# A change to a kernel

A Trainium2 kernel in raw Bass. Each change is traced through the code before it is run; then its result is given, and at the end why.

## The inputs

From the reference program:

~~~python
kernel_name = 'mk_cond_resid_d4_seqx_r4_03d825'
~~~

The reference program's inputs, by name, type and shape:

~~~text
x: float32 [64, 64, 512]
itok_B_1_198: int32 [64]
itok_B_0_7: int32 [64]
itok_B_0_6: int32 [64]
itok_B_0_3: int32 [64]
L0_cond_weights: float32 [200, 64, 64]
L1_cond_weights: float32 [8, 64, 64]
L2_cond_W: float32 [512, 512]
L2_cond_A: float32 [8, 16, 512]
L2_cond_Bm: float32 [8, 512, 16]
L2_cond_scalings: float32 [8]
L3_cond_W_base: float32 [512, 512]
L3_cond_Wt: float32 [512, 512]
L3_cond_A: float32 [4, 16, 512]
L3_cond_B_w: float32 [4, 512, 16]
L3_cond_Wp: float32 [512, 512]
L3_cond_scaling: float32 [4]
~~~

## The kernel

This version passes the check below.

~~~python
from contextlib import ExitStack
import concourse.bass as bass
from concourse import mybir
F32 = mybir.dt.float32
F32R = mybir.dt.float32r
I32 = mybir.dt.int32
ALU = mybir.AluOpType
ACT = mybir.ActivationFunctionType
ET = mybir.EngineType
NP = 32
KC = 4
NX = 4
NS = 4
NTA = 4
NV = 8
NM = 4
NY = 4
NO = 3
NU = 2
WARM = 4
QB = 4
NQ = NP // QB
CL_POOL = (1, 3)
A3T, B2T, B3T, A2T = 0, 256, 768, 1024
WA_COLS = 1536
ID, MB, MK, SC2, SC3, I2 = 0, 128, 130, 134, 135, 136
CC_COLS = 200
VROWS = 576
RG = 4
def build(nc, xT, wa, cc, w2, wbt, wt, wpt, w0t, w1, ivec, ireg, out):
    vd = nc.dram_tensor("v_table", (2 * VROWS, 512), F32).ap()
    vdr = vd.rearrange("(h r) n -> r h n", h=2)
    with ExitStack() as ctx:
        def sb(name, shape, dt=F32):
            return ctx.enter_context(nc.sbuf_tensor(name, shape, dt))
        def sem(name):
            return ctx.enter_context(nc.semaphore(name))
        X = sb("X", [128, NX, 2, KC, 128])
        XS = sb("XS", [128, NS, KC, 256], F32R)
        FH = sb("FH", [128, KC, 512], F32R)
        FL = sb("FL", [128, KC, 512], F32R)
        TA2 = sb("TA2", [128, 8, 8, 16], F32R)
        TE = sb("TE", [128, 4, 8, 16], F32R)
        TAP = sb("TAP", [128, NTA, 8, 64], F32R)
        VP = sb("VP", [128, NV, 512], F32R)
        G3S = VP[:, :, :].rearrange("p (k h) n -> p k h n", h=2)
        W0G = sb("W0G", [128, 2 * QB, 64])
        BD0 = sb("BD0", [128, 2 * QB, 128])
        BD1 = sb("BD1", [128, 2 * QB, 128])
        W1I = sb("W1I", [128, 8, 64])
        MS = sb("MS", [128, NM, 2, 128], F32R)
        YS = sb("YS", [128, NY, 2, 512], F32R)
        W2S = YS
        OUT = sb("OUT", [128, NO, 2, 512])
        WPT = OUT[:, 0:2, :, :].rearrange("p a b n -> p (a b) n")
        B2S = sb("B2S", [128, KC, 2, 128], F32R)
        B3S = sb("B3S", [128, KC, 2, 64], F32R)
        CU = sb("CU", [128, NU, 256])
        DU = sb("DU", [128, NU, 256])
        UU = sb("UU", [128, NU, 128])
        US = sb("US", [128, NU, 2, 128], F32R)
        WA = sb("WA", [128, WA_COLS])
        CC = sb("CC", [128, CC_COLS])
        W2 = sb("W2", [128, KC, 512])
        G3 = sb("G3", [128, KC, 512])
        WT = sb("WT", [128, KC, 512])
        T = WT
        W1R = sb("W1R", [128, 8, 64])
        PT = sb("PT", [128, KC, 2, 64])
        PTS = sb("PTS", [128, KC, 2, 64], F32R)
        HB = sb("HB", [128, 128], F32R)
        BPM = sb("BPM", [128, 4, 128], F32R)
        T3 = sb("T3", [128, 2, 512])
        BC = T3[:, 0, :]
        V3T = sb("V3T", [128, 2, 512], F32R)
        V2U = sb("V2U", [128, 512])
        WPS = sb("WPS", [128, KC, 2, 512], F32R)
        VTS = WPS
        IV = sb("IV", [128, 98], I32)
        IX = sb("IX", [128, 64], I32)
        IR = sb("IR", [1, 192], I32)
        bank = {n: ctx.enter_context(nc.psum_tensor(n, [128, 512], F32))
                for n in ("Y0", "Y1", "Y2", "Z0", "Z1", "U0", "U1", "M")}
        FB = [bank[n] for n in ("Y0", "Y1", "Z0", "Z1")]
        V2B, PB, V3B, BPB = bank["Y2"], bank["U0"], bank["U1"], bank["M"]
        CB = [bank[n] for n in ("U0", "U1", "M", "Y2")]
        BASEB, BTB = bank["U0"], bank["U1"]
        LASTB = [bank[f"Y{(NP - 3) % 3}"], bank[f"Y{(NP - 2) % 3}"]]
        def yb(i):
            return bank[f"Y{i % 3}"]
        def zb(i):
            return bank[f"Z{i % 2}"]
        def ub(i):
            return bank[f"U{i % 2}"]
        def f32(ap):
            return ap.bitcast(F32)
        def wa_k(at, n, k):
            return WA[:, at + n * k:at + n * (k + 1)]
        def ta2(h):
            return TA2[:, :, :, :].rearrange("p a (k h) r -> p h k a r", h=2)[:, h]
        def te(h):
            return TE[:, :, :, :].rearrange("p e (k h) r -> p h k e r", h=2)[:, h]
        def columns(h):
            return slice(256 * h, 256 * h + 256)
        sc2, sc3 = CC[:, SC2:SC2 + 1], CC[:, SC3:SC3 + 1]
        a2v = WA[:, A2T:A2T + 512].rearrange("p (k a r) -> p k a r", k=KC, a=8)
        b2v = WA[:, B2T:B2T + 512].rearrange("p (k n) -> p k n", k=KC)
        b3v = WA[:, B3T:B3T + 256].rearrange("p (k n) -> p k n", k=KC)
        ptb = PB[:, 0:256].rearrange("p (k n) -> p k n", k=KC)
        btb = BTB[:, 0:256].rearrange("p (k e r) -> p k e r", k=KC, e=4)
        dma_ir, dma_iv, dma_cc, dma_wa, dma_a2t, dma_w1, dma_vt = (
            sem(f"dma_{n}") for n in ("ir", "iv", "cc", "wa", "a2t", "w1", "vt"))
        dma_w2 = [sem(f"dma_w2_{k}") for k in range(KC)]
        dma_wbt = [sem(f"dma_wbt_{k}") for k in range(KC)]
        dma_wt = [sem(f"dma_wt_{k}") for k in range(KC)]
        dma_wpt = [sem(f"dma_wpt_{k}") for k in range(KC)]
        dma_x = [sem(f"dma_x{s}") for s in range(NX)]
        dma_out = [sem(f"dma_out{s}") for s in range(NO)]
        dma_v = [sem(f"dma_v{s}") for s in range(NV)]
        dma_w0 = [sem(f"dma_w0_{s}") for s in range(2)]
        pe_warm, pe_p, pe_v3, pe_bp, pe_v2, pe_c, pe_base, pe_f, pe_bt = (
            sem(f"pe_{n}") for n in ("warm", "p", "v3", "bp", "v2", "c", "base", "f", "bt"))
        pe_m, pe_lr1, pe_main, pe_lr2, pe_left, pe_last = (
            sem(f"pe_{n}") for n in ("m", "lr1", "main", "lr2", "left", "last"))
        act_w2h, act_g3h, act_b2h, act_b3h, act_wph, act_pt, act_v3x, act_bph, act_v3h = (
            sem(f"act_{n}") for n in ("w2h", "g3h", "b2h", "b3h", "wph", "pt", "v3x", "bph", "v3h"))
        act_a2h, act_v2u, act_ch, act_bc, act_fh, act_bth = (
            sem(f"act_{n}") for n in ("a2h", "v2u", "ch", "bc", "fh", "bth"))
        act_xh, act_mh, act_cu, act_uh, act_yh, act_out, act_last = (
            sem(f"act_{n}") for n in ("xh", "mh", "cu", "uh", "yh", "out", "last"))
        dve_zero, dve_g2, dve_g3, dve_g3h, dve_w2l, dve_g3l, dve_b2l, dve_b3l, dve_ix = (
            sem(f"dve_{n}") for n in ("zero", "g2", "g3", "g3h", "w2l", "g3l", "b2l", "b3l", "ix"))
        dve_wpl, dve_ptl, dve_v3a, dve_bpl, dve_bpm, dve_v3l, dve_a2l, dve_t, dve_cl = (
            sem(f"dve_{n}") for n in ("wpl", "ptl", "v3a", "bpl", "bpm", "v3l", "a2l", "t", "cl"))
        dve_fl, dve_btl, dve_w1i = (sem(f"dve_{n}") for n in ("fl", "btl", "w1i"))
        dve_xl, dve_tap, dve_ml, dve_du, dve_uu, dve_ul, dve_yl, dve_out = (
            sem(f"dve_{n}") for n in ("xl", "tap", "ml", "du", "uu", "ul", "yl", "out"))
        pool_zero, pool_cl, pool_bd = (sem(f"pool_{n}") for n in ("zero", "cl", "bd"))
        def wait_cl(eng, e):
            if e in CL_POOL:
                eng.wait_ge(pool_cl, CL_POOL.index(e) + 1)
            else:
                eng.wait_ge(dve_cl, e + 1 - sum(j < e for j in CL_POOL))
        def wait_out_slot(eng, g):
            if g >= NO:
                eng.wait_ge(dma_out[g % NO], 16 * (g // NO))
        def table_rows(eng_t, off, count, most):
            return nc.values_load_multi_w_load_instructions(
                IR[0:1, off:off + count], engines=[eng_t], min_val=0, max_val=most,
                skip_runtime_bounds_check_because="rows of the adapter tables, by the reference")[1]
        block = ctx.enter_context(nc.Block())
        @block.sync
        def _(sp):
            def load_x(g):
                if g >= NX:
                    sp.wait_ge(dve_xl, 2 * (g - NX) + 2)
                sp.dma_start(X[:, g % NX, :, :, :], xT[g]).then_inc(dma_x[g % NX], 16)
            def load_w2(k):
                sp.dma_start(W2[:, k, :], w2[:, k, :]).then_inc(dma_w2[k], 16)
            def load_g3(k):
                sp.dma_start(G3[:, k, :], wbt[:, k, :]).then_inc(dma_wbt[k], 16)
            sp.dma_start(CC[:, :], cc).then_inc(dma_cc, 16)
            load_w2(0)
            load_w2(1)
            load_g3(1)
            sp.dma_start(WA[:, 0:A2T], wa[:, 0:A2T]).then_inc(dma_wa, 16)
            for k in range(KC):
                sp.dma_start(WT[:, k, :], wt[:, k, :]).then_inc(dma_wt[k], 16)
            for k in range(KC):
                sp.dma_start(WPT[:, k, :], wpt[:, k, :]).then_inc(dma_wpt[k], 16)
            for k in range(2, KC):
                load_g3(k)
                load_w2(k)
            sp.dma_start(WA[:, A2T:WA_COLS], wa[:, A2T:WA_COLS]).then_inc(dma_a2t, 16)
            load_x(0)
            for h in range(2):
                sp.dma_start(W1R[64 * h:64 * h + 64, :, :], w1).then_inc(dma_w1, 16)
            load_x(1)
            sp.wait_ge(dve_v3l, 1)
            sp.dma_start(vdr[512:576], f32(V3T[0:64, :, :])).then_inc(dma_vt, 16)
            for e in range(4):
                wait_cl(sp, e)
                sp.dma_start(vdr[128 * e:128 * e + 128], f32(VTS[:, e, :, :])).then_inc(dma_vt, 16)
            for g in range(2, NX):
                load_x(g)
            for g in range(NP // 2 - 2):
                if g + NX < NP // 2:
                    load_x(g + NX)
                sp.wait_ge(act_out, 2 * g + 2)
                sp.dma_start(out[256 * g:256 * g + 256, :].rearrange("(j p) n -> p j n", p=128),
                             OUT[:, g % NO, :, :]).then_inc(dma_out[g % NO], 16)
            for i in range(NP - 4, NP - 2):
                sp.wait_ge(act_out, i + 1)
                sp.dma_start(out[128 * i:128 * i + 128, :], OUT[:, (i // 2) % NO, i % 2, :]
                             ).then_inc(dma_out[(i // 2) % NO], 16)
            i, slot = NP - 2, (NP // 2 - 1) % NO
            sp.wait_ge(dve_out, 1)
            sp.dma_start(out[128 * i:128 * i + 128, :], OUT[:, slot, 0, :]).then_inc(dma_out[slot], 16)
            i = NP - 1
            for h in range(2):
                sp.wait_ge(act_last, h + 1)
                sp.dma_start(out[128 * i:128 * i + 128, columns(h)], OUT[:, slot, 1, columns(h)]
                             ).then_inc(dma_out[slot], 16)
            for s in range(NO):
                parts = [2 if g == NP // 2 - 2 else 3 if g == NP // 2 - 1 else 1 for g in range(s, NP // 2, NO)]
                sp.wait_ge(dma_out[s], 16 * sum(parts))
        @block.tensor
        def _(pe):
            pe.wait_ge(dve_zero, 1)
            z = UU[:, :, :].rearrange("p a n -> p (a n)")
            for n in range(WARM):
                pe.matmul(V2B[:, 0:256], UU[:, 0, :], z, start=True, stop=True)
            pe.matmul(V2B[:, 0:128], UU[:, 0, :], z[:, 0:128], start=True, stop=True).then_inc(pe_warm, 1)
            def f_terms(k, l, r, c):
                return pe.matmul(FB[c][:, :], W2S[:, k, l, 128 * c:128 * c + 128], G3S[:, k, r, :],
                                 start=(k + l + r == 0), stop=(k == KC - 1 and r == 1))
            def f_high(k):
                if k == 0:
                    pe.wait_ge(dve_g3h, 1)
                else:
                    pe.wait_ge(act_g3h, k)
                    pe.wait_ge(act_w2h, k + 2)
                for c in (1, 2, 3, 0):
                    if k == 0 and c < 2:
                        pe.wait_ge(act_w2h, 2 - c)
                    f_terms(k, 0, 0, c)
            def f_low2(k):
                pe.wait_ge(dve_w2l, k + 1)
                for c in range(KC):
                    f_terms(k, 1, 0, c)
            def f_low3(k):
                pe.wait_ge(dve_g3l, k + 1)
                for c in range(KC):
                    f_terms(k, 0, 1, c)
            def v2(k):
                pe.wait_ge(dve_g3l, k + 1)
                for l, r in ((0, 0), (0, 1), (1, 0)):
                    last = pe.matmul(V2B[:, :], B2S[:, k, l, :], G3S[:, k, r, :],
                                     start=(k + l + r == 0), stop=(k == KC - 1 and l == 1))
                return last
            f_high(0)
            f_low3(0)
            f_low2(0)
            f_high(1)
            f_low2(1)
            f_low3(1)
            pe.wait_ge(dma_wa, 16)
            for c in range(KC):
                for k in range(KC):
                    if c == 0:
                        pe.wait_ge(dma_wt[k], 16)
                    last = pe.matmul(ptb[:, c, :], WT[:, k, 128 * c:128 * c + 128], wa_k(A3T, 64, k),
                                     start=(k == 0), stop=(k == KC - 1))
            last.then_inc(pe_p, 1)
            pe.wait_ge(dve_b3l, 1)
            for k in range(KC):
                pe.wait_ge(dve_wpl, k + 1)
                for r in range(2):
                    last = pe.matmul(V3B[:, :], B3S[:, k, :, :].rearrange("p h n -> p (h n)"), WPS[:, k, r, :],
                                     start=(k + r == 0), stop=(k + r == KC))
            last.then_inc(pe_v3, 1)
            pe.wait_ge(act_pt, 2)
            for k in range(KC):
                last = pe.matmul(BPB[:, 0:128], PT[:, k, :, :].rearrange("p o n -> p (o n)"), wa_k(B2T, 128, k),
                                 start=(k == 0), stop=(k == KC - 1))
            last.then_inc(pe_bp, 1)
            pe.wait_ge(dve_b2l, 1)
            pe.wait_ge(pe_warm, 1)
            for k in range(KC):
                last = v2(k)
            last.then_inc(pe_v2, 1)
            f_high(2)
            f_low2(2)
            f_low3(2)
            pe.wait_ge(dve_bpm, 1)
            pe.wait_ge(dve_v3l, 1)
            for e in range(4):
                if e == 3:
                    pe.wait_ge(act_v2u, 1)
                pe.matmul(CB[e][:, :], BPM[:, e, :], V3T[:, 0, :], start=True, stop=False)
                pe.matmul(CB[e][:, :], BPM[:, e, :], V3T[:, 1, :], start=False, stop=True).then_inc(pe_c, 1)
            pe.wait_ge(dve_ptl, 1)
            pe.wait_ge(dve_w2l, KC)
            pe.wait_ge(dve_t, 1)
            for k in range(KC):
                for r in range(2):
                    last = pe.matmul(BASEB[:, :], PTS[:, k, :, :].rearrange("p h n -> p (h n)"), W2S[:, k, r, :],
                                     start=(k + r == 0), stop=(k + r == KC))
            last.then_inc(pe_base, 1)
            for c in range(KC):
                f_terms(KC - 1, 0, 0, c)
                f_terms(KC - 1, 1, 0, c)
                f_terms(KC - 1, 0, 1, c).then_inc(pe_f, 1)
            pe.wait_ge(act_bc, 1)
            pe.wait_ge(dve_t, 2)
            for c in range(KC):
                last = pe.matmul(BTB[:, 64 * c:64 * c + 64], BC[:, 128 * c:128 * c + 128], CC[:, I2:I2 + 64],
                                 start=True, stop=True)
            last.then_inc(pe_bt, 1)
            def main(i):
                pe.wait_ge(dve_xl, i + 1)
                if i == 2:
                    pe.wait_ge(dve_t, 4)
                elif i >= 3:
                    pe.wait_ge(dve_yl, i - 2)
                for k in range(KC):
                    if i == 0:
                        pe.wait_ge(dve_fl, k + 1)
                    hi, lo = XS[:, i % NS, k, 0:128], XS[:, i % NS, k, 128:256]
                    pe.matmul(yb(i)[:, :], hi, FH[:, k, :], start=(k == 0), stop=False)
                    pe.matmul(yb(i)[:, :], hi, FL[:, k, :], start=False, stop=False)
                    last = pe.matmul(yb(i)[:, :], lo, FH[:, k, :], start=False, stop=False)
                last.then_inc(pe_main, 1)
            def m(i):
                pe.wait_ge(pool_bd, i // QB + 1)
                if i == 0:
                    pe.wait_ge(dve_t, 3)
                else:
                    pe.wait_ge(dve_ml, i)
                s = i % (2 * QB)
                pe.matmul(bank["M"][:, 0:128], BD0[:, s, :], BD1[:, s, :], start=True, stop=True).then_inc(pe_m, 1)
            def lr1(i):
                pe.wait_ge(dve_xl, i + 1)
                pe.wait_ge(dve_tap, i + 1)
                if i >= 2:
                    pe.wait_ge(dve_du, i - 1)
                for k in range(KC):
                    last = pe.matmul(ub(i)[:, 0:256],
                                     TAP[:, i % NTA, 2 * k:2 * k + 2, :].rearrange("p h n -> p (h n)"),
                                     XS[:, i % NS, k, :], start=(k == 0), stop=(k == KC - 1))
                last.then_inc(pe_lr1, 1)
            def lr2(i):
                pe.wait_ge(dve_ul, i + 1)
                pe.wait_ge(dma_v[i % NV], 16 * (i // NV + 1))
                pe.matmul(yb(i)[:, :], US[:, i % NU, 0, :], VP[:, i % NV, :], start=False, stop=False)
                pe.matmul(yb(i)[:, :], US[:, i % NU, 1, :], VP[:, i % NV, :], start=False, stop=True
                          ).then_inc(pe_lr2, 1)
            def left_terms(o, i, c):
                mh, ml = MS[:, i % NM, 0, :], MS[:, i % NM, 1, :]
                pe.matmul(o, mh, YS[:, i % NY, 0, c], start=True, stop=False)
                pe.matmul(o, mh, YS[:, i % NY, 1, c], start=False, stop=False)
                return pe.matmul(o, ml, YS[:, i % NY, 0, c], start=False, stop=True)
            def left(i):
                pe.wait_ge(dve_yl, i + 1)
                pe.wait_ge(dve_ml, i + 1)
                if i >= 2:
                    pe.wait_ge(act_out, i - 1)
                left_terms(zb(i)[:, :], i, slice(0, 512)).then_inc(pe_left, 1)
            main(0)
            m(0)
            main(1)
            lr1(0)
            lr1(1)
            main(2)
            lr2(0)
            lr2(1)
            lr1(2)
            m(1)
            lr1(3)
            left(0)
            for i in range(3, NP - 1):
                main(i)
                lr2(i - 1)
                lr1(i + 1)
                m(i - 1)
                left(i - 2)
            lr2(NP - 2)
            main(NP - 1)
            m(NP - 2)
            lr2(NP - 1)
            left(NP - 3)
            m(NP - 1)
            left(NP - 2)
            pe.wait_ge(dve_yl, NP)
            pe.wait_ge(dve_ml, NP)
            for h in range(2):
                left_terms(LASTB[h][:, 0:256], NP - 1, columns(h)).then_inc(pe_last, 1)
        @block.scalar
        def _(act):
            def copy(out_, in_):
                return act.activation(out_, in_, ACT.Copy)
            def xh(i):
                g = i // 2
                act.wait_ge(dma_x[g % NX], 16 * (g // NX + 1))
                if i >= NS:
                    act.wait_ge(pe_main, i - NS + 1)
                    act.wait_ge(pe_lr1, i - NS + 1)
                copy(XS[:, i % NS, :, 0:128], X[:, g % NX, i % 2, :, :]).then_inc(act_xh, 1)
            def cu(i):
                act.wait_ge(pe_lr1, i + 1)
                if i >= NU:
                    act.wait_ge(dve_du, i - NU + 1)
                copy(CU[0:64, i % NU, :], ub(i)[64:128, 0:256])
                copy(CU[64:128, i % NU, :], ub(i)[0:64, 0:256]).then_inc(act_cu, 1)
            def uh(i):
                act.wait_ge(dve_uu, i + 1)
                if i >= NU:
                    act.wait_ge(pe_lr2, i - NU + 1)
                for b in range(2):
                    c = slice(64 * b, 64 * b + 64)
                    last = act.activation(US[:, i % NU, 0, c], UU[:, i % NU, c], ACT.Copy,
                                          scale=CC[:, MB + b:MB + b + 1])
                last.then_inc(act_uh, 1)
            def mh(i):
                act.wait_ge(pe_m, i + 1)
                if i >= NM:
                    act.wait_ge(pe_left, i - NM + 1)
                copy(MS[:, i % NM, 0, :], bank["M"][:, 0:128]).then_inc(act_mh, 1)
            def yh(i):
                act.wait_ge(pe_lr2, i + 1)
                if i >= NY:
                    act.wait_ge(pe_left, i - NY + 1)
                copy(YS[:, i % NY, 0, :], yb(i)[:, :]).then_inc(act_yh, 1)
            def out_copy(i):
                act.wait_ge(pe_left, i + 1)
                wait_out_slot(act, i // 2)
                copy(OUT[:, (i // 2) % NO, i % 2, :], zb(i)[:, :]).then_inc(act_out, 1)
            def w2h(k):
                act.wait_ge(dve_g2, k + 1)
                copy(W2S[:, k, 0, :], W2[:, k, :]).then_inc(act_w2h, 1)
            def g3h(k):
                act.wait_ge(dve_g3, k + 1)
                copy(G3S[:, k, 0, :], G3[:, k, :]).then_inc(act_g3h, 1)
            def ch(e):
                act.wait_ge(dve_t, e + 1)
                copy(VTS[:, e, 0, :], T[:, e, :]).then_inc(act_ch, 1)
            def fh(c):
                act.wait_ge(pe_f, c + 1)
                copy(FH[:, c, :], FB[c][:, :]).then_inc(act_fh, 1)
            act.dma_start(G3[:, 0, :], wbt[:, 0, :]).then_inc(dma_wbt[0], 16)
            act.wait_ge(dma_w2[0], 16)
            copy(W2S[:, 0, 0, 128:512], W2[:, 0, 128:512]).then_inc(act_w2h, 1)
            act.wait_ge(dve_g2, 1)
            copy(W2S[:, 0, 0, 0:128], W2[:, 0, 0:128]).then_inc(act_w2h, 1)
            w2h(1)
            g3h(1)
            act.wait_ge(dma_wa, 16)
            copy(B2S[:, :, 0, :], b2v).then_inc(act_b2h, 1)
            copy(B3S[:, :, 0, :], b3v).then_inc(act_b3h, 1)
            for k in range(KC):
                act.wait_ge(dma_wpt[k], 16)
                copy(WPS[:, k, 0, :], WPT[:, k, :]).then_inc(act_wph, 1)
            g3h(2)
            act.wait_ge(pe_p, 1)
            copy(PTS[:, :, 0, :], ptb).then_inc(act_pt, 1)
            copy(PT[:, :, :, :], ptb.rearrange("p k (o n) -> p k o n", o=1).broadcast_to([128, KC, 2, 64])
                 ).then_inc(act_pt, 1)
            w2h(2)
            g3h(3)
            act.wait_ge(pe_v3, 1)
            copy(T3[0:64, 0, :], V3B[64:128, :])
            copy(T3[64:128, 0, :], V3B[0:64, :]).then_inc(act_v3x, 1)
            act.wait_ge(pe_bp, 1)
            copy(HB[:, :], BPB[:, 0:128]).then_inc(act_bph, 1)
            w2h(3)
            act.wait_ge(dma_cc, 16)
            act.wait_ge(dve_v3a, 1)
            act.activation(V3T[:, 0, :], T3[:, 1, :], ACT.Copy, scale=sc3).then_inc(act_v3h, 1)
            act.wait_ge(dma_a2t, 16)
            copy(ta2(0), a2v).then_inc(act_a2h, 1)
            act.wait_ge(pe_v2, 1)
            act.activation(V2U[:, :], V2B[:, :], ACT.Copy, scale=sc2).then_inc(act_v2u, 1)
            xh(0)
            ch(0)
            ch(1)
            ch(2)
            act.wait_ge(pe_base, 1)
            copy(BC[:, :], BASEB[:, :]).then_inc(act_bc, 1)
            ch(3)
            for c in range(KC):
                fh(c)
            act.wait_ge(pe_bt, 1)
            copy(te(0), btb).then_inc(act_bth, 1)
            xh(1)
            mh(0)
            xh(2)
            cu(0)
            cu(1)
            uh(0)
            uh(1)
            xh(3)
            yh(0)
            yh(1)
            cu(2)
            mh(1)
            uh(2)
            xh(4)
            xh(5)
            for i in range(3, NP):
                cu(i)
                if i > 3:
                    mh(i - 2)
                out_copy(i - 3)
                uh(i)
                if i + 3 < NP:
                    xh(i + 3)
                yh(i - 1)
            mh(NP - 2)
            yh(NP - 1)
            mh(NP - 1)
            out_copy(NP - 3)
            for h in range(2):
                act.wait_ge(pe_last, h + 1)
                wait_out_slot(act, NP // 2 - 1)
                copy(OUT[:, (NP // 2 - 1) % NO, 1, columns(h)], LASTB[h][:, 0:256]).then_inc(act_last, 1)
        @block.vector
        def _(dve):
            rows = {}
            def load_rows(g):
                a = table_rows(ET.DVE, 64 + 2 * RG * g, 2 * RG, 7)
                e = table_rows(ET.DVE, 128 + 2 * RG * g, 2 * RG, 3)
                for b in range(2 * RG):
                    rows[2 * RG * g + b] = (a[b], e[b])
            def minus(dst, src, high):
                return dve.tensor_tensor(dst, src, f32(high), ALU.subtract)
            def xl(i):
                dve.wait_ge(act_xh, i + 1)
                minus(XS[:, i % NS, :, 128:256], X[:, (i // 2) % NX, i % 2, :, :],
                      XS[:, i % NS, :, 0:128]).then_inc(dve_xl, 1)
            def tap(i):
                if i >= NTA:
                    dve.wait_ge(pe_lr1, i - NTA + 1)
                if i == 0:
                    dve.wait_ge(dve_btl, 1)
                    dve.wait_ge(dve_a2l, 1)
                for b in range(2):
                    a, e = rows[2 * i + b]
                    c = 32 * b
                    dve.tensor_copy(TAP[:, i % NTA, :, c:c + 16],
                                    TA2[:, bass.DynSlice(a, 1), :, :].rearrange("p o k r -> p (o k) r"))
                    last = dve.tensor_copy(TAP[:, i % NTA, :, c + 16:c + 32],
                                           TE[:, bass.DynSlice(e, 1), :, :].rearrange("p o k r -> p (o k) r"))
                last.then_inc(dve_tap, 1)
            def du(i):
                dve.wait_ge(act_cu, i + 1)
                if i >= NU:
                    dve.wait_ge(dve_uu, i - NU + 1)
                dve.tensor_tensor(DU[:, i % NU, :], ub(i)[:, 0:256], CU[:, i % NU, :], ALU.add).then_inc(dve_du, 1)
            def uu(i):
                dve.wait_ge(dve_du, i + 1)
                if i == 0:
                    dve.wait_ge(pe_warm, 1)
                if i >= NU:
                    dve.wait_ge(act_uh, i - NU + 1)
                    dve.wait_ge(dve_ul, i - NU + 1)
                d = DU[:, i % NU, :]
                dve.tensor_tensor(UU[:, i % NU, :], d[:, 0:128], d[:, 128:256], ALU.add).then_inc(dve_uu, 1)
            def ul(i):
                dve.wait_ge(act_uh, i + 1)
                for b in range(2):
                    c = slice(64 * b, 64 * b + 64)
                    last = dve.scalar_tensor_tensor(out=US[:, i % NU, 1, c], in0=UU[:, i % NU, c],
                                                    scalar=CC[:, MB + b:MB + b + 1],
                                                    in1=f32(US[:, i % NU, 0, c]), op0=ALU.mult, op1=ALU.subtract)
                last.then_inc(dve_ul, 1)
            def ml(i):
                dve.wait_ge(act_mh, i + 1)
                minus(MS[:, i % NM, 1, :], bank["M"][:, 0:128], MS[:, i % NM, 0, :]).then_inc(dve_ml, 1)
            def yl(i):
                dve.wait_ge(act_yh, i + 1)
                minus(YS[:, i % NY, 1, :], yb(i)[:, :], YS[:, i % NY, 0, :]).then_inc(dve_yl, 1)
            def g2(k):
                d = W2[:, k, 128 * k:128 * k + 128]
                dve.wait_ge(dma_w2[k], 16)
                dve.tensor_tensor(d, d, CC[:, ID:ID + 128], ALU.add).then_inc(dve_g2, 1)
            def g3(k):
                d = G3[:, k, 128 * k:128 * k + 128]
                dve.wait_ge(dma_wbt[k], 16)
                dve.tensor_tensor(d, d, CC[:, ID:ID + 128], ALU.add).then_inc(dve_g3, 1)
            def w2l(k):
                dve.wait_ge(act_w2h, k + 2)
                minus(W2S[:, k, 1, :], W2[:, k, :], W2S[:, k, 0, :]).then_inc(dve_w2l, 1)
            def g3l(k):
                if k == 0:
                    dve.wait_ge(dve_g3h, 1)
                else:
                    dve.wait_ge(act_g3h, k)
                minus(G3S[:, k, 1, :], G3[:, k, :], G3S[:, k, 0, :]).then_inc(dve_g3l, 1)
            def t(e):
                dve.wait_ge(pe_c, e + 1)
                if e == 0:
                    dve.wait_ge(act_v2u, 1)
                dve.scalar_tensor_tensor(out=T[:, e, :], in0=CB[e][:, :], scalar=sc2, in1=V2U[:, :],
                                         op0=ALU.mult, op1=ALU.add).then_inc(dve_t, 1)
            def cl(e):
                dve.wait_ge(act_ch, e + 1)
                minus(VTS[:, e, 1, :], T[:, e, :], VTS[:, e, 0, :]).then_inc(dve_cl, 1)
            def fl(c):
                dve.wait_ge(act_fh, c + 1)
                minus(FL[:, c, :], FB[c][:, :], FH[:, c, :]).then_inc(dve_fl, 1)
            dve.memset(UU[:, :, :], 0.0).then_inc(dve_zero, 1)
            dve.wait_ge(dma_cc, 16)
            g3(0)
            dve.wait_ge(dve_g3, 1)
            dve.tensor_copy(G3S[:, 0, 0, :], G3[:, 0, :]).then_inc(dve_g3h, 1)
            g2(0)
            g3l(0)
            w2l(0)
            g2(1)
            g3(1)
            w2l(1)
            g3l(1)
            dve.wait_ge(act_b2h, 1)
            minus(B2S[:, :, 1, :], b2v, B2S[:, :, 0, :]).then_inc(dve_b2l, 1)
            dve.wait_ge(act_b3h, 1)
            minus(B3S[:, :, 1, :], b3v, B3S[:, :, 0, :]).then_inc(dve_b3l, 1)
            dve.wait_ge(dma_iv, 16)
            dve.tensor_scalar(IX[:, 0:32], IV[:, 0:32], 64.0, None, ALU.mult)
            dve.tensor_scalar(IX[:, 32:64], IV[:, 32:64], 16.0, None, ALU.mult)
            dve.tensor_scalar(IV[:, 64:96], IV[:, 64:96], 128.0, None, ALU.mult).then_inc(dve_ix, 1)
            dve.wait_ge(dve_ix, 1)
            dve.tensor_tensor(IX[:, 0:32], IX[:, 0:32], IV[:, 96:97].broadcast_to([128, 32]), ALU.add
                              ).then_inc(dve_ix, 1)
            dve.tensor_tensor(IX[:, 32:64], IX[:, 32:64], IV[:, 64:96], ALU.add).then_inc(dve_ix, 1)
            dve.wait_ge(dve_ix, 3)
            dve.tensor_tensor(IX[:, 32:64], IX[:, 32:64], IV[:, 97:98].broadcast_to([128, 32]), ALU.add
                              ).then_inc(dve_ix, 1)
            for k in range(KC):
                dve.wait_ge(act_wph, k + 1)
                minus(WPS[:, k, 1, :], WPT[:, k, :], WPS[:, k, 0, :]).then_inc(dve_wpl, 1)
            g3(2)
            g2(2)
            g3l(2)
            dve.wait_ge(dma_ir, 16)
            load_rows(0)
            dve.wait_ge(act_pt, 2)
            minus(PTS[:, :, 1, :], PT[:, :, 0, :], PTS[:, :, 0, :]).then_inc(dve_ptl, 1)
            g3(3)
            w2l(2)
            g3l(3)
            g2(3)
            dve.wait_ge(act_v3x, 1)
            dve.tensor_tensor(T3[:, 1, :], V3B[:, :], T3[:, 0, :], ALU.add).then_inc(dve_v3a, 1)
            dve.wait_ge(act_bph, 1)
            minus(HB[64:128, :], BPB[64:128, 0:128], HB[64:128, :]).then_inc(dve_bpl, 1)
            dve.wait_ge(dve_bpl, 1)
            dve.tensor_tensor(BPM[:, :, :], f32(HB[:, :]).rearrange("p (o n) -> p o n", o=1).broadcast_to([128, 4, 128]),
                              CC[:, MK:MK + 4].rearrange("p (e o) -> p e o", o=1).broadcast_to([128, 4, 128]),
                              ALU.mult).then_inc(dve_bpm, 1)
            w2l(3)
            dve.wait_ge(act_v3h, 1)
            dve.scalar_tensor_tensor(out=V3T[:, 1, :], in0=T3[:, 1, :], scalar=sc3, in1=f32(V3T[:, 0, :]),
                                     op0=ALU.mult, op1=ALU.subtract).then_inc(dve_v3l, 1)
            dve.wait_ge(act_a2h, 1)
            minus(ta2(1), a2v, ta2(0)).then_inc(dve_a2l, 1)
            xl(0)
            dve.wait_ge(dma_w1, 32)
            dve.tensor_tensor(W1I[:, :, :], W1R[:, :, :],
                              CC[:, I2:I2 + 64].rearrange("p (o n) -> p o n", o=1).broadcast_to([128, 8, 64]),
                              ALU.add).then_inc(dve_w1i, 1)
            t(0)
            t(1)
            cl(0)
            t(2)
            t(3)
            fl(0)
            fl(1)
            cl(2)
            fl(2)
            fl(3)
            dve.wait_ge(act_bth, 1)
            minus(te(1), btb, te(0)).then_inc(dve_btl, 1)
            xl(1)
            tap(0)
            tap(1)
            xl(2)
            tap(2)
            ml(0)
            tap(3)
            du(0)
            uu(0)
            du(1)
            uu(1)
            ul(0)
            ul(1)
            xl(3)
            yl(0)
            yl(1)
            du(2)
            uu(2)
            ml(1)
            ul(2)
            load_rows(1)
            tap(4)
            xl(4)
            xl(5)
            for i in range(3, NP):
                du(i)
                uu(i)
                if i > 3:
                    ml(i - 2)
                ul(i)
                if i + 2 < NP:
                    if (i + 2) % RG == 0:
                        load_rows((i + 2) // RG)
                    tap(i + 2)
                if i + 3 < NP:
                    xl(i + 3)
                yl(i - 1)
            ml(NP - 2)
            yl(NP - 1)
            ml(NP - 1)
            i = NP - 2
            dve.wait_ge(pe_left, i + 1)
            wait_out_slot(dve, i // 2)
            dve.tensor_copy(OUT[:, (i // 2) % NO, 0, :], zb(i)[:, :]).then_inc(dve_out, 1)
        @block.gpsimd
        def _(pool):
            rows = {}
            def load_rows(g):
                for b, v in enumerate(table_rows(ET.Pool, 32 * g, 32, 7)):
                    rows[32 * g + b] = v
            def gather_w0(i):
                pool.indirect_dma_start(out=W0G[:, i % (2 * QB), :], out_offset=None, in_=w0t,
                                        in_offset=bass.IndirectOffsetOnAxis(ap=IX[:, i:i + 1], axis=0)
                                        ).then_inc(dma_w0[(i // QB) % 2], 16)
            def gather_v(i):
                if i >= NV:
                    pool.wait_ge(pe_lr2, i - NV + 1)
                pool.indirect_dma_start(out=f32(VP[:, i % NV, :]), out_offset=None, in_=vd,
                                        in_offset=bass.IndirectOffsetOnAxis(ap=IX[:, 32 + i:33 + i], axis=0)
                                        ).then_inc(dma_v[i % NV], 16)
            def diagonals(q):
                if q % 4 == 0:
                    pool.wait_ge(dma_ir, 16)
                    load_rows(q // 4)
                if q >= 2:
                    pool.wait_ge(pe_m, QB * (q - 1))
                for g in range(q, q + 1 if q < 2 else min(q + 2, NQ)):
                    pool.wait_ge(dma_w0[g % 2], 16 * QB * (g // 2 + 1))
                if q:
                    for i in range(0 if q == 1 else QB * (q - 1), QB * max(q, 2)):
                        pool.wait_ge(dma_v[i % NV], 16 * (i // NV + 1))
                for i in range(QB * q, QB * q + QB):
                    for b in range(2):
                        h = slice(64 * b, 64 * b + 64)
                        pool.tensor_copy(BD1[h, i % (2 * QB), h],
                                         W1I[h, bass.DynSlice(rows[2 * i + b], 1), :].rearrange("p o n -> p (o n)"))
                r = slice(QB * (q % 2), QB * (q % 2) + QB)
                for b in range(2):
                    h = slice(64 * b, 64 * b + 64)
                    last = pool.tensor_tensor(BD0[h, r, h], W0G[h, r, :],
                                              CC[h, 64 * b:64 * b + 64].rearrange("p (o n) -> p o n", o=1)
                                              .broadcast_to([64, QB, 64]), ALU.add)
                last.then_inc(pool_bd, 1)
            def cl(e):
                pool.wait_ge(act_ch, e + 1)
                pool.tensor_tensor(VTS[:, e, 1, :], T[:, e, :], f32(VTS[:, e, 0, :]), ALU.subtract).then_inc(pool_cl, 1)
            pool.dma_start(IR[:, :], ireg).then_inc(dma_ir, 16)
            pool.dma_start(IV[:, :], ivec).then_inc(dma_iv, 16)
            pool.memset(BD0[:, :, :], 0.0)
            pool.memset(BD1[:, :, :], 0.0).then_inc(pool_zero, 1)
            pool.wait_ge(dve_ix, 4)
            for i in range(QB):
                gather_w0(i)
            pool.wait_ge(pool_zero, 1)
            pool.wait_ge(dma_cc, 16)
            pool.wait_ge(dve_w1i, 1)
            diagonals(0)
            pool.wait_ge(pool_bd, 1)
            for e in CL_POOL:
                cl(e)
            for i in range(QB, 2 * QB):
                gather_w0(i)
            pool.wait_ge(dma_vt, 16 * 5)
            pool.wait_ge(pe_f, KC)
            for i in range(NV):
                gather_v(i)
            diagonals(1)
            pool.wait_ge(pool_bd, 2)
            for i in range(2 * QB, 3 * QB):
                gather_w0(i)
            for q in range(1, NQ):
                if q > 1:
                    pool.wait_ge(pool_bd, q + 1)
                    for i in range(QB * q, QB * q + QB):
                        gather_v(i)
                if q + 2 < NQ:
                    for i in range(QB * (q + 2), QB * (q + 3)):
                        gather_w0(i)
                if q < NQ - 1:
                    diagonals(q + 1)
def kernel(x, itok_B_1_198, itok_B_0_7, itok_B_0_6, itok_B_0_3, L0_cond_weights, L1_cond_weights,
           L2_cond_W, L2_cond_A, L2_cond_Bm, L2_cond_scalings, L3_cond_W_base, L3_cond_Wt, L3_cond_A,
           L3_cond_B_w, L3_cond_Wp, L3_cond_scaling):
    import numpy as np
    import concourse.bacc as bacc
    from concourse.bass_utils import run_bass_kernel_spmd
    f = lambda a: np.asarray(a)
    x = f(x)
    i0, i1, ia, ie = (f(a) for a in (itok_B_1_198, itok_B_0_7, itok_B_0_6, itok_B_0_3))
    def chunks(m):
        n = m.shape[1]
        return m.reshape(4, 128, n).transpose(1, 0, 2).reshape(128, 4 * n)
    a2, b2, a3, b3 = f(L2_cond_A), f(L2_cond_Bm), f(L3_cond_A), f(L3_cond_B_w)
    wa = np.concatenate([
        chunks(a3.transpose(2, 0, 1).reshape(512, 64)),
        chunks(b2.transpose(1, 0, 2).reshape(512, 128)),
        chunks(b3.transpose(1, 0, 2).reshape(512, 64)),
        chunks(a2.transpose(2, 0, 1).reshape(512, 128))], axis=1)
    p = np.arange(128)
    masks = ((p // 32) % 2)[:, None] == np.arange(2)[None, :]
    mk = ((p // 16) % 4)[:, None] == np.arange(4)[None, :]
    sc2 = np.repeat(f(L2_cond_scalings), 16)[:, None]
    sc3 = np.concatenate([np.repeat(f(L3_cond_scaling), 16)] * 2)[:, None]
    eye = np.eye(64, dtype=np.float32)
    cc = np.concatenate([np.eye(128, dtype=np.float32), masks.astype(np.float32), mk.astype(np.float32),
                         sc2, sc3, np.concatenate([eye, eye])], axis=1)
    xT = x.reshape(4096, 512).T.reshape(4, 128, 16, 2, 128).transpose(2, 1, 3, 0, 4)
    layer = (p // 16) % 2
    icon = np.stack([p % 64, (p // 64) * VROWS + layer * 512 + p % 16], axis=1).astype(np.int32)
    two, zero = (np.repeat(v.reshape(32, 2).T, 16, axis=0).reshape(2, 16, 32) for v in (ie, np.zeros_like(ie)))
    one = np.repeat(ia.reshape(32, 2).T, 16, axis=0).reshape(2, 16, 32)
    ivec = np.concatenate([
        np.repeat(i0.reshape(32, 2).T, 64, axis=0),
        np.concatenate([np.stack([one, two], axis=1).reshape(64, 32)] * 2),
        np.concatenate([np.stack([two, zero], axis=1).reshape(64, 32)] * 2),
        icon], axis=1)
    ireg = np.concatenate([i1, ia, ie])[None, :]
    arrays = {
        "xT": xT, "wa": wa, "cc": cc,
        "w2": chunks(f(L2_cond_W)), "wbt": chunks(f(L3_cond_W_base).T),
        "wt": chunks(f(L3_cond_Wt)), "wpt": chunks(f(L3_cond_Wp).T),
        "w0t": f(L0_cond_weights).transpose(0, 2, 1).reshape(12800, 64),
        "w1": f(L1_cond_weights).transpose(1, 0, 2),
        "ivec": ivec, "ireg": ireg,
    }
    arrays = {n: np.ascontiguousarray(a) for n, a in arrays.items()}
    nc = bacc.Bacc("TRN2", target_bir_lowering=False, num_devices=1)
    ap = {n: nc.dram_tensor(n, a.shape, mybir.dt.from_np(a.dtype), kind="ExternalInput").ap()
          for n, a in arrays.items()}
    out = nc.dram_tensor("out", (64, 64, 512), F32, kind="ExternalOutput").ap()
    for n in ("w2", "wbt", "wt", "wpt"):
        ap[n] = ap[n].rearrange("p (k n) -> p k n", k=4)
    build(nc, **ap, out=out.rearrange("b c t -> (b c) t"))
    r = run_bass_kernel_spmd(nc, [arrays], core_ids=[0])
    return r.results[0]["out"]
~~~

## The check

Each version is built for the chip and then run in the instruction-level simulator with its race detector on. The run must end, and the outputs must be finite and agree with the reference within bounds. A version can fail by a data race, a semaphore race, a deadlock, NaN or inf, wrong values, a read of memory that it has not written, or a refusal by the build. The simulator fills memory that was never written with NaN and refuses most reads of bytes that still belong to an earlier tile. The race detector takes semaphore waits and drains, with what follows from them, as order. Queue order serves between TensorE's matmuls and transposes, except in the row-tile case below; on another engine it does not order a compute instruction's write after an earlier compute instruction's read, whatever the distance. It also counts as data races, when nothing orders them, two engines on one PSUM bank and 32-partition quadrant, reads included; two matmuls from different row tiles of one tiling mode into one bank and quadrant; and two Pool instructions in which different Q7 cores both read or both write the same 16 partitions, the cores being counted from each operand's start partition. A wait on an engine's compute instruction covers its earlier compute instructions. Most reads of SBUF or PSUM bytes last written under another tensor's name are refused, padding included.

## Change 1, to the kernel above

~~~diff
--- before.py
+++ after.py
@@ -728,9 +728,6 @@
                     pool.wait_ge(pe_m, QB * (q - 1))
                 for g in range(q, q + 1 if q < 2 else min(q + 2, NQ)):
                     pool.wait_ge(dma_w0[g % 2], 16 * QB * (g // 2 + 1))
-                if q:
-                    for i in range(0 if q == 1 else QB * (q - 1), QB * max(q, 2)):
-                        pool.wait_ge(dma_v[i % NV], 16 * (i // NV + 1))
                 for i in range(QB * q, QB * q + QB):
                     for b in range(2):
                         h = slice(64 * b, 64 * b + 64)
~~~

### Trace

1. The single hunk is in `diagonals(q)` on GpSimd. For q ≥ 1 it removes the waits `pool.wait_ge(dma_v[i % NV], 16 * (i // NV + 1))`. It touches the semaphores `dma_v[0..7]`, the gathers into `VP` (which read `IX[:, 32+i]` and `vd`), and the Pool instructions that follow: copies into `BD1` and adds into `BD0`.

2. Waits removed, by hand.
q=1: range(0, 8), slots 0..7 at 16.
q=2: range(4, 8), slots 4..7 at 16, already met at q=1.
q=3: range(8, 12), slots 0..3 at 32.
q=4: range(12, 16), slots 4..7 at 32.
q=7: range(24, 28), slots 0..3 at 64.
Gathers 28..31 never had a Pool wait.

3. Is the reader of `VP` still ordered after the gather? `lr2(i)` has `pe.wait_ge(dma_v[i % NV], 16 * (i // NV + 1))`. For i=0 that is slot 0 at 16, for i=9 slot 1 at 32, for i=31 slot 7 at 64. These lines are untouched and cover every i.

4. Is the rewrite of a slot ordered after the earlier gather and its read? `gather_v(i)` for i ≥ 8 has `pool.wait_ge(pe_lr2, i - NV + 1)`. For i=8 that is `pe_lr2` ≥ 1, raised by the second matmul of `lr2(0)`, which came after the wait on `dma_v[0]` ≥ 16. For i=31 it is `pe_lr2` ≥ 24, from `lr2(23)`, after `dma_v[7]` ≥ 48. Both write after read and write after write are carried through TensorE.

5. Can two DMAs be in flight on one `dma_v` semaphore? The Trainium skill, "DMA: Bandwidth & Descriptors", warns that a shared semaphore lets a later DMA's increments fill an earlier count. By step 4, gather i is issued only after TensorE passed its wait for gather i−8, so each slot has one DMA in flight and each wait value has one source. The waiter on the old value has passed before the next increment can begin.

6. Do the instructions behind the removed waits share bytes with the gathers? The copies write `BD1` and read `W1I`; the adds write `BD0` and read `W0G` and `CC`. The gathers write `VP` and read `IX` and `vd`. No tensor appears on both lists. `IX` is last written before `dve_ix` reaches 4 and `vd` before `dma_vt` reaches 80, and both waits stay.

7. Do the remaining needs of `diagonals` stand alone? `W0G` reads have their own waits. For q=1 it is `dma_w0[1]` ≥ 64. For q=2, g=2 and 3 give `dma_w0[0]` ≥ 128 and `dma_w0[1]` ≥ 128. For q=3, g=3 and 4 give 128 and 192. For q=7, g=7 gives `dma_w0[1]` ≥ 256. Reuse of `BD0`/`BD1` slots has `pool.wait_ge(pe_m, QB * (q - 1))`: q=2 needs `pe_m` ≥ 4, which frees slots 0..3. The `pool_bd` waits ahead of `gather_w0` are unchanged.

8. Did any engine gain order through `pool_bd` from the removed waits? Its waiters are `m(i)` on TensorE and Pool itself. Previously `pool_bd` ≥ 2 implied that gathers 0..7 had landed, including their reads of `vd` and `IX`. Neither tensor is written afterwards, and `VTS`/`WPS` and `V3T` are the sources of `vd`, not of the gathers. The `G3S` alias of `VP` is covered by `pool.wait_ge(pe_f, KC)` before the first gathers. TensorE touches `VP` later only in `lr2`, behind its own wait, so the lost transitive edge had no user.

9. Does the race detector's rule on two Pool instructions apply between a gather and the following copies? The gathers address `IX[:, col]` and `VP` from partition 0. The copies use `h` = 0:64 or 64:128, so cores counted from partition 64 differ from those of an operand starting at 0. The rule as stated names partitions and not tensors. In the passing code the waits separated `gather_v` from `diagonals`, and for q from 2 to 6 the extra wait on group q+1 of `dma_w0` likewise drains each `gather_w0` batch. At q=3 both kinds were fully drained: w0 groups 3 and 4, and v 8..11. That pattern suggests every gather was deliberately finished before Pool compute. Read as a conflict on the same bytes, the rule is closed by step 6, since the tensors are disjoint. Whether an in-flight SWDGE gather counts as a Pool instruction on partitions alone, the Trainium skill does not say. The printed code has a test of it: `cl(1)` and `cl(3)` precede `gather_w0(4..7)` with no wait on `pool_cl`, which overlaps Pool compute with gathers on disjoint tensors.

10. Deadlock or unfinished DMAs? Removing waits adds no cycle. All 32 gathers are awaited by `lr2` before the final stores. Outstanding gathers stay bounded at 8 for v, by `pe_lr2`, plus the w0 batches.

11. No fault is certain or traced to shared bytes. The riskiest access is the gather into `VP[:, i % NV, :]` running beside Pool compute and ahead of its reader. It is closed by `pe.wait_ge(dma_v[i % NV], 16 * (i // NV + 1))` in `lr2` and `pool.wait_ge(pe_lr2, i - NV + 1)` in `gather_v`. The residual risk is the Q7 rule in step 9. The version is expected to pass.

Verdict before the run: it passes the check (chance of passing: 85 in 100).

### Result

The version failed with a data race.

~~~text
RaceCondition: Serialization hazard (Pool instruction with Q7 core 4 reading SBUF partitions 64-79 then Pool instruction with Q7 core 0 reading SBUF partitions 64-79): the earlier instruction completes at semaphore $130 >= 16 and engine Pool has only waited for $130 >= 0 when the current instruction issues; two Q7 cores both reading, or both writing, the same 16 SBUF partitions at the same time can corrupt data and hang the Pool engine (seen on trn2 hardware). Make the Pool engine wait for the earlier instruction's completion before it issues the current one.
Earlier instruction:
I-4085 :  PL DMACopy out=[dt.float32@VP_set:[[4096, 128], [1, 512]]] in=[dt.float32@v_table_set:[[512, 1152], [1, 512]], dt.int32@IX_set+32:[[64, 128], [1, 1]], R[Pool_last_index_4083]] queue=qPoolDynamic mode=Copy oob_is_err=True cce_op=AluOpType.bypass single_packet=False ant_dge_precooked=False  update:S[dma_v0]+=16
Current instruction:
I-4115 :  PL TensorCopy out=[dt.float32@BD1_set+66112:[[1024, 64], [1, 64]]] in=[dt.float32@W1I_set:R[Pool_tmp_4122][[512, 64], [1, 64]]] 
~~~

## Why change 1 failed

Another version passed the same check. Against the failing version (the hunks that bear on the fault; 9 others are left out):

~~~diff
--- before.py
+++ after.py
@@ -728,6 +729,9 @@
                     pool.wait_ge(pe_m, QB * (q - 1))
                 for g in range(q, q + 1 if q < 2 else min(q + 2, NQ)):
                     pool.wait_ge(dma_w0[g % 2], 16 * QB * (g // 2 + 1))
+                if q:
+                    for i in range(0 if q == 1 else QB * (q - 1), QB * max(q, 2)):
+                        pool.wait_ge(dma_v[i % NV], 16 * (i // NV + 1))
                 for i in range(QB * q, QB * q + QB):
                     for b in range(2):
                         h = slice(64 * b, 64 * b + 64)
~~~

The earlier instruction, I-4085, is `gather_v(0)`: it reads `IX_set+32` and increments `dma_v0`. For I-4115, the offset 66112 = 64·1024 + 4·128 + 64 gives partition 64, slot 4, column 64. That is the `pool.tensor_copy(BD1[h, ...], W1I[h, ...])` for i=4, b=1 in `diagonals(1)`.

The deciding rule comes from the check and the message: two Pool instructions may not overlap where different Q7 cores read the same 16 partitions, with cores counted from each operand's start. The tensors need not match. The gather's index column starts at partition 0, so core 4 reads 64-79. `W1I[h]` starts at 64, so core 0 reads them. The b=0 copy uses the gather's own cores and is not flagged.

After the change `diagonals(1)` waits only on `dma_w0[1]` ≥ 64, so Pool has waited for nothing on `dma_v[0]`. The original kernel was protected by `pool.wait_ge(dma_v[i % NV], 16 * (i // NV + 1))` over i = 0..7. The repair restores that wait, which removes the overlap rather than hiding it.

The message says such overlap can corrupt data and hang the Pool engine, as seen on trn2 hardware. This version was not run on a chip.

The trace in hindsight. Step 9 reached the rule, the differing cores and the pattern of drained gathers, then dismissed them: "Read as a conflict on the same bytes, the rule is closed by step 6, since the tensors are disjoint." That reading was assumed. The check's wording names partitions and includes "both read", and two reads of the same bytes are no ordinary race, so a byte reading could not be meant.

The offered test was empty. `cl` uses `VTS[:, e, 1, :]` and `T[:, e, :]`, which start at partition 0 like the gathers, so the cores match and the rule is never exercised. The `h` = 64:128 operands in `diagonals` do differ.

The loop `range(q, q + 1 if q < 2 else min(q + 2, NQ))` waits, for q from 2 to 6, for a `W0G` group that `diagonals(q)` does not read, which points to draining as its purpose. The counts in steps 2, 4 and 7 are correct. Step 11 ranked the wrong access first, and the two waits it calls closing order TensorE and the reuse of a slot, not the gather against the Pool copies. No second fault was named.

To carry over. When a wait on an indirect gather's semaphore is removed from the Pool queue, compare the start partitions of the gather's SBUF operands with those of the Pool instructions that follow. Under this check a different start over shared partitions that both instructions read needs a wait or an explicit drain between them even when the tensors are disjoint.
